# A change to a kernel

A Trainium2 kernel in raw Bass for eight cores. Each change is traced through the code before it is run; then its result is given, and at the end why.

## The inputs

From the reference program:

~~~python
kernel_name = 'mk_recurrent_d1_jaxref_1024_9c03bb'
def setup_inputs(seed: int = 0):
    np.random.seed(seed)
    _w = jnp.asarray
    def _L0_attn_setup():
        import jax, jax.numpy as jnp
        import numpy as np
        EMBED_DIM = 1024
        NUM_HEADS = 16
        HEAD_DIM = EMBED_DIM // NUM_HEADS
        BATCH = 2
        SEQ = 2048
        key = jax.random.key(seed)
        ks = jax.random.split(key, 9)
        f16 = jnp.float16
        def w(k):
            return (jax.random.normal(k, (EMBED_DIM, EMBED_DIM), dtype=jnp.float32) * 0.02).astype(f16)
        def b(k):
            return (jax.random.normal(k, (EMBED_DIM,), dtype=jnp.float32) * 0.02).astype(f16)
        hidden = (jax.random.normal(ks[0], (BATCH, SEQ, EMBED_DIM), dtype=jnp.float32) * 0.5).astype(f16)
        return {'hidden_states': hidden, 'wq': w(ks[1]), 'bq': b(ks[2]), 'wk': w(ks[3]), 'bk': b(ks[4]), 'wv': w(ks[5]), 'bv': b(ks[6]), 'wo': w(ks[7]), 'bo': b(ks[8])}
    _L0_attn_in = _L0_attn_setup()
    def _L0_ffn_setup():
        import jax, jax.numpy as jnp
        import numpy as np
        R = 64
        key = jax.random.key(seed)
        k1, k2, k3 = jax.random.split(key, 3)
        B, S, D_IN, D_OUT = (8, 4096, 1024, 1024)
        x = jax.random.normal(k1, (B, S, D_IN), dtype=jnp.float32)
        weight = jax.random.normal(k2, (D_OUT, D_IN), dtype=jnp.float32) * (1.0 / np.sqrt(D_IN))
        disha = jax.random.normal(k3, (R, D_OUT), dtype=jnp.float32) * 0.01
        return {'x': x, 'weight': weight, 'disha': disha}
    _L0_ffn_in = _L0_ffn_setup()
    _d = {
        "L0_attn_hidden_states": _L0_attn_in["hidden_states"],
        "L0_attn_wq": _L0_attn_in["wq"],
        "L0_attn_bq": _L0_attn_in["bq"],
        "L0_attn_wk": _L0_attn_in["wk"],
        "L0_attn_bk": _L0_attn_in["bk"],
        "L0_attn_wv": _L0_attn_in["wv"],
        "L0_attn_bv": _L0_attn_in["bv"],
        "L0_attn_wo": _L0_attn_in["wo"],
        "L0_attn_bo": _L0_attn_in["bo"],
        "L0_ffn_weight": _L0_ffn_in["weight"],
        "L0_ffn_disha": _L0_ffn_in["disha"],
    }
    _x0 = _d["L0_attn_hidden_states"]
    _d["L0_attn_hidden_states"] = jax.random.normal(jax.random.fold_in(jax.random.key(seed), 1), (8, 2048, 1024), dtype=_x0.dtype)
    del _x0
    return _d
~~~

## The kernel

This version passes the check below. Parts that the changes do not touch are left out, as marked.

~~~python
import numpy as np
import concourse.bass as bass
import concourse.mybir as mybir
from concourse.bass_utils import run_bass_kernel_spmd
from contextlib import ExitStack
F32 = mybir.dt.float32
F16 = mybir.dt.float16
AF = mybir.ActivationFunctionType
ALU = mybir.AluOpType
T, E, H, D = 2048, 1024, 16, 64
NP = 128
NTT = T // NP
ECH = E // NP
NTC = 4
NPAIR = H // 2
MM_US = 0.2155
EXP_SET = "natural_log_exp_and_others"
def batches():
    out, u = [], 0
    for tc in range(NTC):
        for p in range(NPAIR):
            for sc in range(0, 4 * tc + 4, 2):
                out.append((tc, p, [(u + i, sc + i, max(0, sc + i - 4 * tc) * NP) for i in range(2)]))
                u += 2
    return out
def fillers(tc):
    q = []
    n = 4 * (tc + 1)
    for p in range(1, NPAIR):
        q += [("K", tc, p), ("Q", tc, p)]
        if tc < 3:
            if 2 <= p <= 5:
                q.append(("T", n + p - 2))
            if p <= 4:
                q.append(("LN", n + p - 1))
        if tc == 0 and p >= 4:
            q += [("WEFF", 2 * p - 8), ("WEFF", 2 * p - 7)]
        if tc == 1 and p <= 4:
            q += [("WEFF", 2 * p + 6), ("WEFF", 2 * p + 7)]
        if (tc, p) in GATES:
            q.append(("GB",) + GATES[tc, p])
    if tc < 3:
        q += [("V", tt, h) for tt in range(n, n + 4) for h in range(2)]
        q += [("K", tc + 1, 0), ("Q", tc + 1, 0)]
        if (tc, 8) in GATES:
            q.append(("GB",) + GATES[tc, 8])
    else:
        q += [("GB", 14, 15), ("WO",), ("GAP", 40)]
        q += [("O", tt, h) for tt in range(12) for h in range(2)]
    return q
GATES = {(1, 5): (0, 1), (1, 8): (2, 3), (2, 2): (4, 5), (2, 5): (6, 7), (2, 8): (8, 9), (3, 3): (10, 11),
         (3, 7): (12, 13)}
WEIGHT = {"T": 2, "LN": 0, "WEFF": 0, "WO": 0, "GB": 4 * ECH}
BOUNDARY = 16
def weight(w):
    return w[1] if w[0] == "GAP" else WEIGHT.get(w[0], ECH)
def schedule():
    order, due, tiles = [], [], []
    now = [0.0]
    bs = batches()
    def later(us, *token):
        due.append((now[0] + us, len(due), token))
    burst = [False]
    def advance(us):
        now[0] += us
        for d in sorted(x for x in due if x[0] <= now[0]):
            if not (burst[0] and d[2][0] in ("LNR", "LNA", "XL")):
                due.remove(d)
                order.append(d[2])
    def tile(kind, *which):
        n = len(tiles)
        tiles.append((kind,) + which)
        return n
    def evict(n):
        kind = tiles[n][0]
        order.append(("EV", n) + tiles[n])
        if kind == "Q" and tiles[n][1] * 8 + tiles[n][2] + 3 < 32:
            order.append(("WQK", tiles[n][1] * 8 + tiles[n][2] + 3))
        if kind == "V" and tiles[n][1:] == (NTT - 1, 1):
            order.append(("BO",))
        if kind == "O":
            tt, h = tiles[n][1:]
            later(2.5, "ST", tt, h)
            if h == 1 and tt + 2 < 12:
                later(2.5, "XR", tt + 2)
            if (tt, h) == (3, 1):
                order.append(("XF",))
    def whole(kind, *which):
        n = tile(kind, *which)
        if kind == "T":
            order.append(("T", n) + which)
            advance(0.6)
        else:
            order.append(("MM", n, 0, ECH))
            advance(ECH * MM_US)
        evict(n)
    def ln(tt):
        order.append(("LNS", tt))
        later(2.5, "LNR", tt)
        later(4.0, "LNA", tt)
        if tt + 2 < NTT:
            later(5.5, "XL", tt + 2)
    for c in range(3):
        order.append(("WQK", c))
    order += [("LNS", 0), ("LNR", 0), ("LNS", 1), ("LNR", 1), ("LNA", 0)]
    for tt in range(4):
        n = tile("T", tt)
        order.append(("T", n, tt))
        evict(n)
        if tt < 2:
            order += [("LNS", tt + 2), ("LNR", tt + 2)]
        if tt < 3:
            order.append(("LNA", tt + 1))
        for h in range(2):
            whole("V", tt, h)
    for tt in (4, 5):
        order.append(("XL", tt))
    order += [("WL", 0), ("WL", 1)]
    whole("K", 0, 0)
    whole("Q", 0, 0)
    cur = [None, 0]
    def fill(q, count):
        done = 0
        while done < count and (q or cur[0] is not None):
            if cur[0] is None:
                w = q.pop(0)
                if w[0] == "LN":
                    ln(w[1])
                    continue
                if w[0] == "WEFF":
                    order.append(w)
                    if w[1] + 2 < 2 * ECH:
                        order.append(("WL", w[1] + 2))
                    continue
                if w[0] == "WO":
                    order.append(w)
                    continue
                if w[0] == "GAP":
                    done += w[1]
                    continue
                if w[0] == "T":
                    whole(*w)
                    done += 2
                    continue
                if w[0] == "GB":
                    order.append(("SILU",))
                    burst[0] = True
                    for tt in w[1:]:
                        for h in range(2):
                            whole("G", tt, h)
                    burst[0] = False
                    order.append(("EXP",))
                    done += 4 * ECH
                    continue
                cur[0], cur[1] = tile(*w), 0
            n, a = cur
            b = min(ECH, a + count - done)
            order.append(("MM", n, a, b))
            advance((b - a) * MM_US)
            done += b - a
            cur[1] = b
            if b == ECH:
                evict(n)
                cur[0] = None
        return done
    lag = []
    def values(b):
        tc, p, units = bs[b]
        order.append(("PV", b))
        advance(sum(2 * (512 - off) for _, _, off in units) / 2400)
        if units[1][1] == 4 * tc + 3:
            k = tc * 8 + p
            order.append(("LNK", k))
            if k < 31:
                later(2.2, "NRM", k)
            return True
        return False
    xb = [(tt, h) for tt in range(12, 16) for h in range(2)]
    for tc in range(NTC):
        q = fillers(tc)
        total = sum(weight(w) for w in q)
        columns = sum(1024 - u[0][2] - u[1][2] for c, _, u in bs if c == tc)
        seen = emitted = 0
        if tc == 3:
            order += [("XR", 0), ("XR", 1)]
        for b, (c, p, units) in enumerate(bs):
            if c != tc:
                continue
            if units[0][1] == 0:
                while p > 0 and any(w[0] in "KQ" and w[1:] == (tc, p) for w in q):
                    emitted += fill(q, ECH)
                if cur[0] is not None and tiles[cur[0]][0] in "KQ":
                    emitted += fill(q, ECH - cur[1])
            order += [("S", b), ("E", b, 0)]
            n = sum(512 - off for _, _, off in units)
            advance(n / 2400 + 0.2)
            lag.append(b)
            end = len(lag) > 2 and values(lag.pop(0))
            order.append(("E", b, 1))
            if tc == 3 and p >= 6 and units[0][1] % 4 == 2 and xb:
                order.append(("XB",) + xb.pop(0))
            seen += n
            want = max(total * seen // columns - emitted, BOUNDARY if end else 0)
            if want > 0:
                emitted += fill(q, want)
        emitted += fill(q, 10000)
    while lag:
        values(lag.pop(0))
    last = [tile("O", tt, h) for tt in range(12, 16) for h in range(2)]
    for n in last[:6]:
        order.append(("MM", n, 0, ECH - 1))
    order.append(("NRM", 31))
    for n in last[:6]:
        order.append(("MM", n, ECH - 1, ECH))
    for i, n in enumerate(last):
        if i >= 6:
            order.append(("MM", n, 0, ECH))
        order.append(("EV", n) + tiles[n])
        order.append(("ST",) + tiles[n][1:])
    advance(100.0)
    assert not due and not xb
    return order, tiles
def build_program():
    nc = bass.Bass("TRN2", target_bir_lowering=False)
    x_d = nc.dram_tensor("x", [T, E], F16, kind="ExternalInput").ap()
    wqk_d = nc.dram_tensor("wqk", [NPAIR, NP, 2 * ECH * NP], F16, kind="ExternalInput").ap()
    wv_d = nc.dram_tensor("wv", [2, NP, ECH, 512], F16, kind="ExternalInput").ap()
    wo_d = nc.dram_tensor("wo", [NP, ECH, E], F16, kind="ExternalInput").ap()
    wT_d = nc.dram_tensor("wT", [E, E], F32, kind="ExternalInput").ap()
    disha_d = nc.dram_tensor("disha", [64, E], F32, kind="ExternalInput").ap()
    bqk_d = nc.dram_tensor("bqk", [NP, 2 * ECH], F16, kind="ExternalInput").ap()
    bv_d = nc.dram_tensor("bv", [1, E], F16, kind="ExternalInput").ap()
    bo_d = nc.dram_tensor("bo", [1, E], F16, kind="ExternalInput").ap()
    tri_d = nc.dram_tensor("tri", [NP, NP], F16, kind="ExternalInput").ap()
    eye_d = nc.dram_tensor("eye", [NP, NP], F16, kind="ExternalInput").ap()
    out_d = nc.dram_tensor("out", [T, E], F32, kind="ExternalOutput").ap()
    base = (nc.sbuf_base + 31) // 32 * 32
    top = nc.sbuf_top
    used = 0
    def at(name, shape, dtype, off=None):
        nonlocal used
        per = int(np.prod(shape[1:])) * mybir.dt.size(dtype)
        if off is None:
            off = used
            used += (per + 31) // 32 * 32
        assert base + off + per <= top, (name, off, per, top - base)
        return nc.alloc_sbuf_tensor_at(name, shape, dtype, offset=base + off)
    KT = at("KT", [NP, ECH, T], F16)
    Vp = at("Vp", [NP, NTT, NPAIR, 192], F16)
    XG = at("XG", [NP, NTT + 1, ECH, NP], F16)
    o_QA = used
    QA = [at(f"QA{i}", [NP, ECH, 512], F16) for i in range(NTC - 1)]
# ... lines 253 to 255 left out
    wv = at("wv_sb", [NP, 2, ECH, 512], F16)
    wo = at("wo_sb", [NP, ECH, E], F16, o_weff)
    QA.append(at("QA3", [NP, ECH, 512], F16, o_wv))
    esb = [at(f"esb{i}", [NP, 512], F32, o_wv + 8192 + 2048 * i) for i in range(4)]
    o_wqk = used
    wqk = [at(f"wqk{i}", [NP, 2, ECH, NP], F16) for i in range(3)]
    o_PT = used
    PT = [at(f"PT{i}", [NP, 2, 512], F16) for i in range(6)]
    Rb = [at(f"Rb{i}", [NP, 512], F32) for i in range(2)]
    xin = [at(f"xin{i}", [NP, E], F16) for i in range(2)]
    o_xn = used
    xn = at("xn", [NP, E], F16)
    tmp = at("tmp", [NP, 512], F32, o_xn)
    tri = at("tri_sb", [NP, NP], F16)
    eye = at("eye_sb", [NP, NP], F16)
    o_bvo = used
    bvb = at("bvb", [NP, E], F16)
    bob = at("bob", [NP, E], F16, o_bvo)
# ... lines 274 to 288 left out
    ORDER, TILES = schedule()
    BS = batches()
    UNITS = [(u, tc, p, sc, off) for tc, p, units in BS for u, sc, off in units]
    masks = list(np.cumsum([1 if sc >= 4 * tc else 0 for _, tc, _, sc, _ in UNITS]))
    nth, seen = [], {}
    for t in TILES:
        nth.append(seen.get(t[0], 0))
        seen[t[0]] = nth[-1] + 1
    o_nth = {t[1:]: nth[n] for n, t in enumerate(TILES) if t[0] == "O"}
    tile_no = {t: n for n, t in enumerate(TILES)}
    def bank_of(n):
        k = n - (len(TILES) - 8)
        if k < 0 or k >= 6:
            return n % 2
        return (n % 2) if k < 2 else 2 + (k - 2)
    with ExitStack() as ctx:
        e = ctx.enter_context
        PSS = e(nc.psum_tensor("PSS", [NP, 4, 512], F32))
        PSO = e(nc.psum_tensor("PSO", [NP, 2, 512], F32))
        PSF = e(nc.psum_tensor("PSF", [NP, 2, 512], F32))
        sem = lambda n: e(nc.semaphore(n))
        s_eye, s_tri, s_bqk16, s_bv, s_bo, s_d2 = (sem(n) for n in ("s_eye", "s_tri", "s_bqk16", "s_bv", "s_bo", "s_d2"))
        s_wv = [sem(f"s_wv{i}") for i in range(2)]
        s_wo = sem("s_wo")
        s_wqk = [sem(f"s_wqk{i}") for i in range(3)]
        s_wt = [sem(f"s_wt{i}") for i in range(2)]
        s_xf = [sem(f"s_xf{i}") for i in range(4)]
        s_x = [sem(f"s_x{i}") for i in range(2)]
# ... lines 317 to 319 left out
        s_tile = sem("s_tile")
        s_ev = {k: sem(f"s_ev{k}") for k in "TVKQGO"}
        s_s, s_exp, s_mask, s_pv = sem("s_s"), sem("s_exp"), sem("s_mask"), sem("s_pv")
        s_lnl, s_rb, s_nrm = sem("s_lnl"), sem("s_rb"), sem("s_nrm")
        s_mul, s_add, s_addp, s_bog, s_xb = (sem(n) for n in ("s_mul", "s_add", "s_addp", "s_bog", "s_xb"))
        s_out = [sem(f"s_out{i}") for i in range(4)]
        s_outlast = sem("s_outlast")
        block = e(nc.Block())
        def ps(n):
            b = bank_of(n)
            return PSF[:, b, :] if b < 2 else PSS[:, b - 2, :]
        psT = [PSF.ap().bitcast(F16)[:, i, :] for i in range(2)]
        tri2 = bass.AP(tri.ap().tensor, tri.ap().offset, [list(tri.ap().ap[0]), [0, 2], [1, NP]])
        def out_buffer(m):
            return esb[m % 4] if m < 24 else elast[m - 24]
        def keys(tc, ec):
            return XG[:, 4 * tc + 1:4 * tc + 5, ec, :]
        @block.sync
        def sync_program(sp):
            sp.dma_start(out=xfirst[0][:], in_=x_d[0:NP, :]).then_inc(s_xf[0], 16)
            sp.dma_start(out=eye[:], in_=eye_d).then_inc(s_eye, 16)
            for tt in range(1, 3):
                sp.dma_start(out=xfirst[tt][:], in_=x_d[tt * NP:(tt + 1) * NP, :]).then_inc(s_xf[tt], 16)
            sp.dma_start(out=wv[:, 0], in_=wv_d[0]).then_inc(s_wv[0], 16)
            sp.dma_start(out=xfirst[3][:], in_=x_d[3 * NP:4 * NP, :]).then_inc(s_xf[3], 16)
            sp.dma_start(out=bvb[:], in_=bv_d.to_broadcast([NP, E])).then_inc(s_bv, 16)
            sp.dma_start(out=wv[:, 1], in_=wv_d[1]).then_inc(s_wv[1], 16)
            sp.dma_start(out=bqk16[:], in_=bqk_d).then_inc(s_bqk16, 16)
            sp.dma_start(out=tri[:], in_=tri_d).then_inc(s_tri, 16)
            for t in ORDER:
                if t[0] == "WQK":
                    c = t[1]
                    if c >= 3:
                        sp.wait_ge(s_tile, tile_no["Q", (c - 3) // 8, (c - 3) % 8] + 1)
                    sp.dma_start(out=wqk[c % 3][:], in_=wqk_d[c % 8].rearrange(
                        "p (a e o) -> p a e o", a=2, e=ECH)).then_inc(s_wqk[c % 3], 16)
                elif t[0] == "XL" and t[1] >= 4:
                    tt = t[1]
                    if tt >= 6:
                        sp.wait_ge(s_xn, tt - 1)
                    sp.dma_start(out=xin[tt % 2][:], in_=x_d[tt * NP:(tt + 1) * NP, :]).then_inc(s_x[tt % 2], 16)
                elif t[0] == "WL":
                    i, ec, h = t[1], t[1] // 2, t[1] % 2
# ... lines 363 to 369 left out
                elif t[0] == "BO":
                    sp.wait_ge(s_ev["V"], 2 * NTT)
                    sp.dma_start(out=bob[:], in_=bo_d.to_broadcast([NP, E])).then_inc(s_bo, 16)
                elif t[0] == "WO":
                    sp.wait_ge(s_tile, tile_no["G", NTT - 1, 1] + 1)
                    sp.dma_start(out=wo[:], in_=wo_d).then_inc(s_wo, 16)
                elif t[0] == "XR":
# ... lines 377 to 379 left out
                    else:
                        sp.wait_ge(s_add, 2 * tt - 2)
                    sp.dma_start(out=xin[tt % 2][:], in_=x_d[tt * NP:(tt + 1) * NP, :]).then_inc(s_x[tt % 2], 16)
                elif t[0] == "XF":
                    sp.wait_ge(s_tile, tile_no["O", 3, 1] + 1)
                    for i in range(4):
                        sp.dma_start(out=xlast[i][:], in_=x_d[(12 + i) * NP:(13 + i) * NP, :]).then_inc(s_xl, 16)
                elif t[0] == "ST":
                    _, tt, h = t
                    m = o_nth[tt, h]
                    if m >= 24 and m % 2 == 0:
                        sp.wait_ge(s_addp, (m - 24) // 2 + 1)
                    else:
                        sp.wait_ge(s_add, m + 1 if m < 24 else 24 + (m - 24) // 2 + 1)
                    sp.dma_start(out=out_d[tt * NP:(tt + 1) * NP, h * 512:(h + 1) * 512],
                                 in_=out_buffer(m)[:]).then_inc(s_out[m % 4] if m < 24 else s_outlast, 16)
            for i in range(4):
                sp.wait_ge(s_out[i], 16 * len(range(i, 24, 4)))
            sp.wait_ge(s_outlast, 16 * 8)
        @block.tensor
        def tensor_program(pe):
            pe.wait_ge(s_eye, 16)
            def bank_free(n):
                if n >= 2 and bank_of(n) < 2:
                    before = n - 2 if n < len(TILES) - 2 else n - 6
                    pe.wait_ge(s_ev[TILES[before][0]], nth[before] + 1)
            for t in ORDER:
                if t[0] == "T":
                    _, n, tt = t
                    pe.wait_ge(s_xn, tt + 1)
                    bank_free(n)
                    for j in range(ECH):
                        ins = pe.transpose(psT[n % 2][:, j * NP:(j + 1) * NP], xn[:, j * NP:(j + 1) * NP], eye[:])
                    ins.then_inc(s_tile, 1)
                elif t[0] == "MM":
                    _, n, a, b = t
                    kind, i, j = TILES[n]
                    if a == 0:
                        bank_free(n)
                        if kind == "V":
                            pe.wait_ge(s_ev["T"], i + 1)
                            pe.wait_ge(s_wv[j], 16)
                        elif kind in "KQ":
                            pe.wait_ge(s_ev["T"], 4 * i + 4)
                            pe.wait_ge(s_wqk[(8 * i + j) % 3], 16 * ((8 * i + j) // 3 + 1))
                        elif kind == "G":
                            pe.wait_ge(s_weff, 2 * ECH)
                        else:
                            pe.wait_ge(s_nrm, 8 * (i // 4) + 8 - (b < ECH and i >= 12))
                            pe.wait_ge(s_wo, 16)
                            if bank_of(n) >= 2:
                                pe.wait_ge(s_exp, len(UNITS))
                    elif kind == "O" and i >= 12:
                        pe.wait_ge(s_nrm, 32)
                    for ec in range(a, b):
                        if kind == "V":
# ... lines 436 to 445 left out
                    if b == ECH:
                        ins.then_inc(s_tile, 1)
                elif t[0] == "S":
                    tc, p, units = BS[t[1]]
                    if units[0][1] == 0:
                        pe.wait_ge(s_ev["K"], 8 * tc + p + 1)
                        pe.wait_ge(s_ev["Q"], 8 * tc + p + 1)
                    for i, (u, sc, off) in enumerate(units):
                        if u >= 2:
                            pe.wait_ge(s_exp, u - 1)
                        for h in range(2):
                            ins = pe.matmul(PSS[:, 2 * i + h, off:512],
# ... lines 458 to 460 left out
                elif t[0] == "PV":
                    tc, p, units = BS[t[1]]
                    for u, sc, off in units:
                        if sc >= 4 * tc:
                            pe.wait_ge(s_mask, int(masks[u]))
                        else:
                            pe.wait_ge(s_exp, u + 1)
                        if sc == 0 and u > 0:
                            pe.wait_ge(s_nrm, 8 * tc + p)
                        pe.wait_ge(s_ev["V"], 2 * sc + p // 4 + 1)
                        if u == 0:
                            pe.wait_ge(s_ones, 1)
                        first, last = sc == 0, sc == 4 * tc + 3
                        pe.matmul(PSO[:, 0, off:512], Vp[:, sc, p, 0:128], PT[u % 6][:, 0, off:512],
                                  start=first, stop=last)
                        pe.matmul(PSO[:, 1, off:512], Vp[:, sc, p, 64:192], PT[u % 6][:, 1, off:512],
                                  start=first, stop=last).then_inc(s_pv, 1)
        @block.vector
        def vector_program(dve):
            for t in ORDER:
                if t[0] == "LNS":
# ... lines 482 to 485 left out
                    else:
                        x = xin[tt % 2]
                        dve.wait_ge(s_x[tt % 2], 16 * (tt // 2 - 1))
                    if tt >= 2:
                        dve.wait_ge(s_mv, tt - 1)
# ... lines 491 to 496 left out
                elif t[0] == "LNA":
                    tt = t[1]
                    dve.wait_ge(s_rstd, tt + 1)
                    if tt >= 1:
                        dve.wait_ge(s_tile, tile_no["T", tt - 1] + 1)
                    x = xfirst[tt] if tt < 4 else xin[tt % 2]
                    dve.tensor_scalar(xn[:], x[:], mv[tt % 2][:, 0:1], rstd[tt % 2][:],
                                      ALU.subtract, ALU.mult).then_inc(s_xn, 1)
                elif t[0] == "WEFF":
                    ec, h = t[1] // 2, t[1] % 2
# ... lines 507 to 511 left out
                elif t[0] == "EV" and t[2] == "T" and t[3] >= 4:
                    _, n, _, tt = t
                    dve.wait_ge(s_tile, n + 1)
                    dve.tensor_copy(XG[:, tt + 1, :, :].rearrange("p a b -> p (a b)"), psT[n % 2]).then_inc(s_ev["T"], 1)
                elif t[0] == "EV" and t[2] == "V":
                    _, n, _, tt, h = t
                    if tt + h == 0:
                        dve.wait_ge(s_bv, 16)
                    dve.wait_ge(s_tile, n + 1)
                    v = Vp[:, tt, 4 * h:4 * h + 4, :]
                    v = bass.AP(v.tensor, v.offset, [list(v.ap[0]), [192, 4], [128, 2], [1, 64]])
                    dve.tensor_tensor(v, ps(n).rearrange("p (a b c) -> p a b c", a=4, b=2),
                                      bvb[:, h * 512:(h + 1) * 512].rearrange("p (a b c) -> p a b c", a=4, b=2),
                                      ALU.add).then_inc(s_ev["V"], 1)
                elif t[0] == "EV" and t[2] in "KQ":
                    _, n, kind, tc, p = t
                    if kind == "K" and tc + p == 0:
                        dve.wait_ge(s_bqk16, 16)
                        dve.tensor_copy(bqk[:], bqk16[:]).then_inc(s_cst, 1)
                        dve.wait_ge(s_cst, 1)
                    dve.wait_ge(s_tile, n + 1)
                    if kind == "K":
                        dve.tensor_scalar(KT[:, p, tc * 512:(tc + 1) * 512], ps(n), bqk[:, p:p + 1], None,
                                          ALU.add).then_inc(s_ev["K"], 1)
                    else:
                        if tc == 2 and p == 0:
                            dve.wait_ge(s_weff, 2 * ECH)
                        dve.tensor_scalar(QA[tc][:, p, :], ps(n), bqk[:, 8 + p:9 + p], None,
                                          ALU.add).then_inc(s_ev["Q"], 1)
                elif t[0] == "EV" and t[2] == "O":
                    _, n, _, tt, h = t
                    m = nth[n]
                    c = slice(h * 512, (h + 1) * 512)
                    g = XG[:, tt, 4 * h:4 * h + 4, :].rearrange("p a b -> p (a b)")
                    dve.wait_ge(s_tile, n + 1)
                    dve.wait_ge(s_ev["G"], 2 * tt + h + 1)
                    if m < 24:
                        if m == 0:
                            dve.wait_ge(s_bo, 16)
                        else:
                            dve.wait_ge(s_add, m)
                        dve.tensor_tensor(tmp[:], ps(n), bob[:, c], ALU.add).then_inc(s_ev["O"], 1)
                        dve.wait_ge(s_ev["O"], m + 1)
                        dve.tensor_tensor(tmp[:], tmp[:], g, ALU.mult).then_inc(s_mul, 1)
                        dve.wait_ge(s_mul, m + 1)
                        dve.wait_ge(s_x[tt % 2], 16 * (6 + tt // 2 + 1))
                        if m >= 4:
                            dve.wait_ge(s_out[m % 4], 16 * (m // 4))
                        dve.tensor_tensor(esb[m % 4][:], tmp[:], xin[tt % 2][:, c], ALU.add).then_inc(s_add, 1)
                    else:
                        if m == 30:
                            dve.wait_ge(s_addp, 1)
                            dve.wait_ge(s_add, 25)
                        t_m = tlast[(m - 24) % 6]
                        dve.tensor_tensor(t_m[:], ps(n), g, ALU.mult).then_inc(s_ev["O"], 1)
                        if m % 2 == 1:
                            dve.wait_ge(s_ev["O"], m + 1)
                            dve.wait_ge(s_xb, m - 23)
                            dve.tensor_tensor(out_buffer(m)[:], out_buffer(m)[:], t_m[:], ALU.add).then_inc(s_add, 1)
                elif t[0] == "NRM":
                    k = t[1]
                    tc, p = k // 8, k % 8
                    dve.wait_ge(s_rb, k + 1)
                    dve.tensor_tensor(QA[tc][0:64, p, :], PSO[0:64, 0, :], Rb[k % 2][0:64, :], ALU.mult)
                    dve.tensor_tensor(QA[tc][64:128, p, :], PSO[64:128, 1, :], Rb[k % 2][64:128, :],
                                      ALU.mult).then_inc(s_nrm, 1)
        @block.scalar
        def scalar_program(act):
            act.preload_act_table_set(EXP_SET)
            act.wait_ge(s_cst0, 1)
            for t in ORDER:
                if t[0] == "LNR":
                    tt = t[1]
                    act.wait_ge(s_mv, tt + 1)
                    if tt >= 2:
                        act.wait_ge(s_xn, tt - 1)
                    act.activation(lnv[tt % 2][:], mv[tt % 2][:, 1:2], AF.Ln, bias=epsc[:]).then_inc(s_ln, 1)
                    act.wait_ge(s_ln, tt + 1)
                    act.activation(rstd[tt % 2][:], lnv[tt % 2][:], AF.Exp, scale=-0.5).then_inc(s_rstd, 1)
                elif t[0] == "SILU":
                    act.preload_act_table(AF.Silu)
                elif t[0] == "EXP":
                    act.preload_act_table_set(EXP_SET)
                elif t[0] == "EV" and t[2] == "G":
                    _, n, _, tt, h = t
                    act.wait_ge(s_tile, n + 1)
                    g = XG[:, tt, 4 * h:4 * h + 4, :].rearrange("p a b -> p (a b)")
                    act.activation(g, ps(n), AF.Silu).then_inc(s_ev["G"], 1)
                elif t[0] == "EV" and t[2] == "T" and t[3] < 4:
                    _, n, _, tt = t
                    act.wait_ge(s_tile, n + 1)
                    act.activation(XG[:, tt + 1, :, :].rearrange("p a b -> p (a b)"), psT[n % 2],
                                   AF.Copy).then_inc(s_ev["T"], 1)
                elif t[0] == "E":
                    tc, p, units = BS[t[1]]
# ... lines 607 to 612 left out
                elif t[0] == "LNK":
# ... lines 614 to 618 left out
                    R = Rb[k % 2]
                    act.activation(R[0:64, :], PSO[64:128, 0, :], AF.Ln)
                    act.activation(R[64:128, :], PSO[0:64, 1, :], AF.Ln).then_inc(s_lnl, 1)
                    act.wait_ge(s_lnl, k + 1)
                    act.activation(R[:], R[:], AF.Exp, scale=-1.0).then_inc(s_rb, 1)
        @block.gpsimd
        def gpsimd_program(pool):
# ... lines 626 to 629 left out
            for t in ORDER:
                if t[0] == "S":
                    tc, p, units = BS[t[1]]
                    for u, sc, off in units:
                        if sc >= 4 * tc:
                            pool.wait_ge(s_exp, u + 1)
                            a = PT[u % 6][:, :, off:off + NP]
                            pool.tensor_tensor(a, a, tri2, ALU.mult).then_inc(s_mask, 1)
                elif t[0] == "XB":
                    _, tt, h = t
                    m = o_nth[tt, h]
                    c = slice(h * 512, (h + 1) * 512)
                    if m == 24:
                        pool.wait_ge(s_bo, 16)
                        pool.wait_ge(s_xl, 64)
                        pool.wait_ge(s_tile, tile_no["Q", 3, 7] + 1)
                    if m == 30:
                        pool.wait_ge(s_tile, tile_no["O", 7, 1] + 1)
                    pool.wait_ge(s_ev["G"], 2 * tt + h + 1)
                    g = XG[:, tt, 4 * h:4 * h + 4, :].rearrange("p a b -> p (a b)")
                    pool.tensor_tensor(out_buffer(m)[:], bob[:, c], g, ALU.mult).then_inc(s_bog, 1)
                    pool.wait_ge(s_bog, m - 23)
                    pool.tensor_tensor(out_buffer(m)[:], out_buffer(m)[:], xlast[tt - 12][:, c],
                                       ALU.add).then_inc(s_xb, 1)
                elif t[0] == "EV" and t[2] == "O":
                    _, n, _, tt, h = t
                    m = nth[n]
                    if m >= 24 and m % 2 == 0:
                        pool.wait_ge(s_ev["O"], m + 1)
                        pool.tensor_tensor(out_buffer(m)[:], out_buffer(m)[:], tlast[(m - 24) % 6][:],
                                           ALU.add).then_inc(s_addp, 1)
    return nc
def make_inputs(inputs):
    f16 = np.float16
    x = np.asarray(inputs["L0_attn_hidden_states"])
    wq = np.asarray(inputs["L0_attn_wq"])
    wk = np.asarray(inputs["L0_attn_wk"])
    wv = np.asarray(inputs["L0_attn_wv"])
# ... lines 668 to 673 left out
    disha = np.asarray(inputs["L0_ffn_disha"])
    def by_pair(a):
        return a.reshape(NPAIR, NP, ECH, NP).transpose(0, 3, 2, 1)
    def by_row(a):
        return np.ascontiguousarray(a.reshape(E, ECH, NP).transpose(2, 1, 0))
    common = dict(
        wqk=np.ascontiguousarray(np.stack([by_pair(wk), by_pair(wq)], axis=2)).reshape(NPAIR, NP, 2 * ECH * NP),
        wv=np.ascontiguousarray(by_row(wv).reshape(NP, ECH, 2, 512).transpose(2, 0, 1, 3)), wo=by_row(wo),
# ... lines 682 to 689 left out
    return [dict(x=np.ascontiguousarray(x[b]), **common) for b in range(8)]
def kernel(**inputs):
    in_maps = make_inputs(inputs)
    nc = build_program()
    res = run_bass_kernel_spmd(nc, in_maps, core_ids=list(range(8)))
    return np.stack([res.results[b]["out"] for b in range(8)], axis=0)
~~~

## The check

Each version is built for the chip and then run in the instruction-level simulator with its race detector on. The run must end, and the outputs must be finite and agree with the reference within bounds. A version can fail by a data race, a semaphore race, a deadlock, NaN or inf, wrong values, a read of memory that it has not written, or a refusal by the build. The simulator fills memory that was never written with NaN and refuses most reads of bytes that still belong to an earlier tile. The race detector takes semaphore waits and drains, with what follows from them, as order. Queue order serves between TensorE's matmuls and transposes, except in the row-tile case below; on another engine it does not order a compute instruction's write after an earlier compute instruction's read, whatever the distance. It also counts as data races, when nothing orders them, two engines on one PSUM bank and 32-partition quadrant, reads included; two matmuls from different row tiles of one tiling mode into one bank and quadrant; and two Pool instructions in which different Q7 cores both read or both write the same 16 partitions, the cores being counted from each operand's start partition. A wait on an engine's compute instruction covers its earlier compute instructions. Most reads of SBUF or PSUM bytes last written under another tensor's name are refused, padding included.

## Change 1, to the kernel above

~~~diff
--- before.py
+++ after.py
@@ -24,43 +24,33 @@
                 u += 2
     return out
 def fillers(tc):
-    q = []
-    n = 4 * (tc + 1)
-    for p in range(1, NPAIR):
-        q += [("K", tc, p), ("Q", tc, p)]
-        if tc < 3:
-            if 2 <= p <= 5:
-                q.append(("T", n + p - 2))
-            if p <= 4:
-                q.append(("LN", n + p - 1))
-        if tc == 0 and p >= 4:
-            q += [("WEFF", 2 * p - 8), ("WEFF", 2 * p - 7)]
-        if tc == 1 and p <= 4:
-            q += [("WEFF", 2 * p + 6), ("WEFF", 2 * p + 7)]
-        if (tc, p) in GATES:
-            q.append(("GB",) + GATES[tc, p])
-    if tc < 3:
-        q += [("V", tt, h) for tt in range(n, n + 4) for h in range(2)]
-        q += [("K", tc + 1, 0), ("Q", tc + 1, 0)]
-        if (tc, 8) in GATES:
-            q.append(("GB",) + GATES[tc, 8])
-    else:
-        q += [("GB", 14, 15), ("WO",), ("GAP", 40)]
-        q += [("O", tt, h) for tt in range(12) for h in range(2)]
+    n = 4 * tc
+    K = [[("K", t, p), ("Q", t, p)] for t in (tc, tc + 1) for p in range(NPAIR)]
+    v0, v1 = ([("V", tt, h) for tt in range(n, n + 4)] for h in range(2))
+    if tc == 3:
+        o = [("O", tt, h) for tt in range(12) for h in range(2)]
+        return [v0 + K[2][:1], K[2][1:] + K[3] + K[4][:1], K[4][1:] + K[5] + K[6] + K[7] + v1[:1], v1[1:3],
+                v1[3:] + o[:4], o[4:11], o[11:18], o[18:]]
+    q = [K[1] if tc == 0 else v0, K[2] + v1[:1], K[3] + v1[1:2], K[4] + v1[2:], K[5], K[6], K[7], K[8] + K[9]]
+    for i in range(4):
+        q[i].append(("LN", n + 4 + i))
+        q[i + 1].insert(1, ("T", n + 4 + i))
+    for i in range(16):
+        if i // 2 == 4 * tc + (i // 2) % 4:
+            q[(4 if tc == 0 else 0) + i // 2 % 4].append(("WEFF", i))
     return q
-GATES = {(1, 5): (0, 1), (1, 8): (2, 3), (2, 2): (4, 5), (2, 5): (6, 7), (2, 8): (8, 9), (3, 3): (10, 11),
-         (3, 7): (12, 13)}
-WEIGHT = {"T": 2, "LN": 0, "WEFF": 0, "WO": 0, "GB": 4 * ECH}
-BOUNDARY = 16
+GATES = {(1, 5): (0, 1), (1, 6): (2, 3), (1, 7): (4, 5), (2, 2): (6, 7), (2, 7): (8, 9), (3, 0): (10, 11),
+         (3, 2): (12, 13), (3, 3): (14, 15)}
+WEIGHT = {"T": 2, "LN": 0, "WEFF": 0}
 def weight(w):
-    return w[1] if w[0] == "GAP" else WEIGHT.get(w[0], ECH)
+    return WEIGHT.get(w[0], ECH)
 def schedule():
     order, due, tiles = [], [], []
     now = [0.0]
+    burst = [False]
     bs = batches()
     def later(us, *token):
         due.append((now[0] + us, len(due), token))
-    burst = [False]
     def advance(us):
         now[0] += us
         for d in sorted(x for x in due if x[0] <= now[0]):
@@ -80,9 +70,11 @@
             order.append(("BO",))
         if kind == "O":
             tt, h = tiles[n][1:]
-            later(2.5, "ST", tt, h)
+            wait = max([0.0] + [x[0] - now[0] for x in due if x[2][0] == "NRM"])
+            later(wait, "OM", n, tt, h)
+            later(wait + 2.2, "ST", tt, h)
             if h == 1 and tt + 2 < 12:
-                later(2.5, "XR", tt + 2)
+                later(wait + 2.2, "XR", tt + 2)
             if (tt, h) == (3, 1):
                 order.append(("XF",))
     def whole(kind, *which):
@@ -100,22 +92,17 @@
         later(4.0, "LNA", tt)
         if tt + 2 < NTT:
             later(5.5, "XL", tt + 2)
-    for c in range(3):
-        order.append(("WQK", c))
-    order += [("LNS", 0), ("LNR", 0), ("LNS", 1), ("LNR", 1), ("LNA", 0)]
+    order += [("LNS", 0), ("LNR", 0), ("LNA", 0), ("LNS", 1), ("LNR", 1), ("LNS", 2), ("LNR", 2)]
     for tt in range(4):
-        n = tile("T", tt)
-        order.append(("T", n, tt))
-        evict(n)
-        if tt < 2:
-            order += [("LNS", tt + 2), ("LNR", tt + 2)]
+        whole("T", tt)
         if tt < 3:
             order.append(("LNA", tt + 1))
-        for h in range(2):
-            whole("V", tt, h)
-    for tt in (4, 5):
-        order.append(("XL", tt))
-    order += [("WL", 0), ("WL", 1)]
+        if tt == 0:
+            order += [("LNS", 3), ("LNR", 3)]
+        if tt > 0:
+            whole("V", tt - 1, 0)
+    whole("V", 3, 0)
+    order += [("XL", 4), ("XL", 5), ("WL", 0), ("WL", 1)]
     whole("K", 0, 0)
     whole("Q", 0, 0)
     cur = [None, 0]
@@ -132,25 +119,9 @@
                     if w[1] + 2 < 2 * ECH:
                         order.append(("WL", w[1] + 2))
                     continue
-                if w[0] == "WO":
-                    order.append(w)
-                    continue
-                if w[0] == "GAP":
-                    done += w[1]
-                    continue
                 if w[0] == "T":
                     whole(*w)
                     done += 2
-                    continue
-                if w[0] == "GB":
-                    order.append(("SILU",))
-                    burst[0] = True
-                    for tt in w[1:]:
-                        for h in range(2):
-                            whole("G", tt, h)
-                    burst[0] = False
-                    order.append(("EXP",))
-                    done += 4 * ECH
                     continue
                 cur[0], cur[1] = tile(*w), 0
             n, a = cur
@@ -163,6 +134,23 @@
                 evict(n)
                 cur[0] = None
         return done
+    def gate(tts):
+        done = fill([], ECH)
+        order.append(("SILU",))
+        burst[0] = True
+        for tt in tts:
+            for h in range(2):
+                whole("G", tt, h)
+        burst[0] = False
+        order.append(("EXP",))
+        if tts == (14, 15):
+            order.append(("WO",))
+        return done
+    def needed(q, want):
+        done = 0
+        while any(w in q for w in want) or (cur[0] is not None and tiles[cur[0]] in want):
+            done += fill(q, ECH - cur[1] if cur[0] is not None else ECH)
+        return done
     lag = []
     def values(b):
         tc, p, units = bs[b]
@@ -172,52 +160,68 @@
             k = tc * 8 + p
             order.append(("LNK", k))
             if k < 31:
-                later(2.2, "NRM", k)
-            return True
-        return False
+                later(2.3, "NRM", k)
+            return tc, p
+        return None
     xb = [(tt, h) for tt in range(12, 16) for h in range(2)]
+    q, over = [], 0
     for tc in range(NTC):
-        q = fillers(tc)
-        total = sum(weight(w) for w in q)
-        columns = sum(1024 - u[0][2] - u[1][2] for c, _, u in bs if c == tc)
-        seen = emitted = 0
         if tc == 3:
             order += [("XR", 0), ("XR", 1)]
-        for b, (c, p, units) in enumerate(bs):
-            if c != tc:
-                continue
-            if units[0][1] == 0:
-                while p > 0 and any(w[0] in "KQ" and w[1:] == (tc, p) for w in q):
-                    emitted += fill(q, ECH)
-                if cur[0] is not None and tiles[cur[0]][0] in "KQ":
-                    emitted += fill(q, ECH - cur[1])
-            order += [("S", b), ("E", b, 0)]
-            n = sum(512 - off for _, _, off in units)
-            advance(n / 2400 + 0.2)
-            lag.append(b)
-            end = len(lag) > 2 and values(lag.pop(0))
-            order.append(("E", b, 1))
-            if tc == 3 and p >= 6 and units[0][1] % 4 == 2 and xb:
-                order.append(("XB",) + xb.pop(0))
-            seen += n
-            want = max(total * seen // columns - emitted, BOUNDARY if end else 0)
-            if want > 0:
-                emitted += fill(q, want)
-        emitted += fill(q, 10000)
-    while lag:
-        values(lag.pop(0))
+        slots = fillers(tc)
+        for p in range(NPAIR):
+            mine = [b for b, x in enumerate(bs) if x[:2] == (tc, p)]
+            over += needed(q, [("K", tc, p), ("Q", tc, p)])
+            q += slots[p]
+            quota = sum(weight(w) for w in slots[p]) - over
+            act = [sum(0.22 + 2 * (512 - off) * 0.83e-3 for _, _, off in bs[b][2]) for b in mine]
+            own = [sum(3 * (512 - off) / 2400 for _, _, off in bs[b][2]) + 0.2 for b in mine]
+            before = (tc, p - 1) if p else (tc - 1, 7)
+            if before not in GATES and before[0] >= 0:
+                act[1] += 2.0
+            level = (sum(own) + max(quota, 0) * MM_US) / sum(act)
+            share = [max(0.0, level * a - o) / MM_US for a, o in zip(act, own)]
+            scale = max(quota, 0) / sum(share)
+            due_by, emitted = 0.0, 0
+            for i, b in enumerate(mine):
+                units = bs[b][2]
+                order.extend([("S", b), ("E", b, 0)])
+                advance(sum(512 - off for _, _, off in units) / 2400 + 0.2)
+                lag.append(b)
+                end = None
+                if len(lag) > 2:
+                    c, r, old = bs[lag[0]]
+                    for u, sc, _ in old:
+                        emitted += needed(q, [("V", sc, r // 4)])
+                    end = values(lag.pop(0))
+                order.append(("E", b, 1))
+                if tc == 3 and p >= 6 and units[0][1] in ((2, 6, 10, 14) if p == 6 else (0, 2, 6, 8)):
+                    order.append(("XB",) + xb.pop(0))
+                if end in GATES:
+                    emitted += gate(GATES[end])
+                due_by += share[i] * scale
+                want = int(due_by + 0.5) - emitted
+                if want > 0:
+                    emitted += fill(q, want)
+            over = emitted - quota
+    fill(q, 10000)
+    assert not q
     last = [tile("O", tt, h) for tt in range(12, 16) for h in range(2)]
-    for n in last[:6]:
+    values(lag.pop(0))
+    for n in last[:2]:
+        order.append(("MM", n, 0, ECH - 1))
+    values(lag.pop(0))
+    for n in last[2:4]:
         order.append(("MM", n, 0, ECH - 1))
     order.append(("NRM", 31))
-    for n in last[:6]:
+    advance(100.0)
+    for n in last[:4]:
         order.append(("MM", n, ECH - 1, ECH))
     for i, n in enumerate(last):
-        if i >= 6:
+        if i >= 4:
             order.append(("MM", n, 0, ECH))
         order.append(("EV", n) + tiles[n])
         order.append(("ST",) + tiles[n][1:])
-    advance(100.0)
     assert not due and not xb
     return order, tiles
 def build_program():
@@ -263,9 +267,7 @@
     PT = [at(f"PT{i}", [NP, 2, 512], F16) for i in range(6)]
     Rb = [at(f"Rb{i}", [NP, 512], F32) for i in range(2)]
     xin = [at(f"xin{i}", [NP, E], F16) for i in range(2)]
-    o_xn = used
     xn = at("xn", [NP, E], F16)
-    tmp = at("tmp", [NP, 512], F32, o_xn)
     tri = at("tri_sb", [NP, NP], F16)
     eye = at("eye_sb", [NP, NP], F16)
     o_bvo = used
@@ -295,6 +297,8 @@
         nth.append(seen.get(t[0], 0))
         seen[t[0]] = nth[-1] + 1
     o_nth = {t[1:]: nth[n] for n, t in enumerate(TILES) if t[0] == "O"}
+    BY_DVE = [27, 31]
+    BY_POOL = [24, 25, 26, 28, 29, 30]
     tile_no = {t: n for n, t in enumerate(TILES)}
     def bank_of(n):
         k = n - (len(TILES) - 8)
@@ -343,14 +347,17 @@
             sp.dma_start(out=wv[:, 0], in_=wv_d[0]).then_inc(s_wv[0], 16)
             sp.dma_start(out=xfirst[3][:], in_=x_d[3 * NP:4 * NP, :]).then_inc(s_xf[3], 16)
             sp.dma_start(out=bvb[:], in_=bv_d.to_broadcast([NP, E])).then_inc(s_bv, 16)
-            sp.dma_start(out=wv[:, 1], in_=wv_d[1]).then_inc(s_wv[1], 16)
             sp.dma_start(out=bqk16[:], in_=bqk_d).then_inc(s_bqk16, 16)
             sp.dma_start(out=tri[:], in_=tri_d).then_inc(s_tri, 16)
+            for c in range(3):
+                sp.dma_start(out=wqk[c][:], in_=wqk_d[c].rearrange(
+                    "p (a e o) -> p a e o", a=2, e=ECH)).then_inc(s_wqk[c], 16)
+                if c == 1:
+                    sp.dma_start(out=wv[:, 1], in_=wv_d[1]).then_inc(s_wv[1], 16)
             for t in ORDER:
                 if t[0] == "WQK":
                     c = t[1]
-                    if c >= 3:
-                        sp.wait_ge(s_tile, tile_no["Q", (c - 3) // 8, (c - 3) % 8] + 1)
+                    sp.wait_ge(s_tile, tile_no["Q", (c - 3) // 8, (c - 3) % 8] + 1)
                     sp.dma_start(out=wqk[c % 3][:], in_=wqk_d[c % 8].rearrange(
                         "p (a e o) -> p a e o", a=2, e=ECH)).then_inc(s_wqk[c % 3], 16)
                 elif t[0] == "XL" and t[1] >= 4:
@@ -387,10 +394,12 @@
                 elif t[0] == "ST":
                     _, tt, h = t
                     m = o_nth[tt, h]
-                    if m >= 24 and m % 2 == 0:
-                        sp.wait_ge(s_addp, (m - 24) // 2 + 1)
+                    if m < 24:
+                        sp.wait_ge(s_add, m + 1)
+                    elif m in BY_DVE:
+                        sp.wait_ge(s_add, 24 + BY_DVE.index(m) + 1)
                     else:
-                        sp.wait_ge(s_add, m + 1 if m < 24 else 24 + (m - 24) // 2 + 1)
+                        sp.wait_ge(s_addp, BY_POOL.index(m) + 1)
                     sp.dma_start(out=out_d[tt * NP:(tt + 1) * NP, h * 512:(h + 1) * 512],
                                  in_=out_buffer(m)[:]).then_inc(s_out[m % 4] if m < 24 else s_outlast, 16)
             for i in range(4):
@@ -425,7 +434,7 @@
                         elif kind == "G":
                             pe.wait_ge(s_weff, 2 * ECH)
                         else:
-                            pe.wait_ge(s_nrm, 8 * (i // 4) + 8 - (b < ECH and i >= 12))
+                            pe.wait_ge(s_nrm, 8 * (i // 4) + 8 - (b < ECH))
                             pe.wait_ge(s_wo, 16)
                             if bank_of(n) >= 2:
                                 pe.wait_ge(s_exp, len(UNITS))
@@ -548,26 +557,28 @@
                     if m < 24:
                         if m == 0:
                             dve.wait_ge(s_bo, 16)
-                        else:
-                            dve.wait_ge(s_add, m)
-                        dve.tensor_tensor(tmp[:], ps(n), bob[:, c], ALU.add).then_inc(s_ev["O"], 1)
-                        dve.wait_ge(s_ev["O"], m + 1)
-                        dve.tensor_tensor(tmp[:], tmp[:], g, ALU.mult).then_inc(s_mul, 1)
-                        dve.wait_ge(s_mul, m + 1)
-                        dve.wait_ge(s_x[tt % 2], 16 * (6 + tt // 2 + 1))
                         if m >= 4:
                             dve.wait_ge(s_out[m % 4], 16 * (m // 4))
-                        dve.tensor_tensor(esb[m % 4][:], tmp[:], xin[tt % 2][:, c], ALU.add).then_inc(s_add, 1)
+                        dve.tensor_tensor(esb[m % 4][:], ps(n), bob[:, c], ALU.add).then_inc(s_ev["O"], 1)
                     else:
                         if m == 30:
-                            dve.wait_ge(s_addp, 1)
-                            dve.wait_ge(s_add, 25)
+                            dve.wait_ge(s_addp, 2)
                         t_m = tlast[(m - 24) % 6]
                         dve.tensor_tensor(t_m[:], ps(n), g, ALU.mult).then_inc(s_ev["O"], 1)
-                        if m % 2 == 1:
+                        if m in BY_DVE:
                             dve.wait_ge(s_ev["O"], m + 1)
                             dve.wait_ge(s_xb, m - 23)
                             dve.tensor_tensor(out_buffer(m)[:], out_buffer(m)[:], t_m[:], ALU.add).then_inc(s_add, 1)
+                elif t[0] == "OM":
+                    _, n, tt, h = t
+                    m = nth[n]
+                    c = slice(h * 512, (h + 1) * 512)
+                    g = XG[:, tt, 4 * h:4 * h + 4, :].rearrange("p a b -> p (a b)")
+                    dve.wait_ge(s_ev["O"], m + 1)
+                    dve.tensor_tensor(esb[m % 4][:], esb[m % 4][:], g, ALU.mult).then_inc(s_mul, 1)
+                    dve.wait_ge(s_mul, m + 1)
+                    dve.wait_ge(s_x[tt % 2], 16 * (6 + tt // 2 + 1))
+                    dve.tensor_tensor(esb[m % 4][:], esb[m % 4][:], xin[tt % 2][:, c], ALU.add).then_inc(s_add, 1)
                 elif t[0] == "NRM":
                     k = t[1]
                     tc, p = k // 8, k % 8
@@ -654,7 +665,7 @@
                 elif t[0] == "EV" and t[2] == "O":
                     _, n, _, tt, h = t
                     m = nth[n]
-                    if m >= 24 and m % 2 == 0:
+                    if m in BY_POOL:
                         pool.wait_ge(s_ev["O"], m + 1)
                         pool.tensor_tensor(out_buffer(m)[:], out_buffer(m)[:], tlast[(m - 24) % 6][:],
                                            ALU.add).then_inc(s_addp, 1)
~~~

### Trace

1. Hunks, in order.
 - `fillers` is rewritten into eight slots per tc. V(tt,0) and V(tt,1) become separate runs, produced in block tc itself. GB, WO and GAP leave the queue, and `GATES` and `WEIGHT` change.
 - `evict` for O: a new token `OM`, with ST and XR delayed after it.
 - Prologue: WQK tokens removed, new order of LNS/LNR/LNA/T, and only V(0..3,0) made there.
 - `fill` loses its GB, WO and GAP branches. `gate` and `needed` are added.
 - The main loop is reworked (slots per pair, quotas), and the tail is regrouped as 2+2+4 tiles.
 - `tmp` is removed, and `BY_DVE`/`BY_POOL` are added.
 - Sync: the first three wqk loads are direct, `wv[:, 1]` comes later, and the ST waits go by list.
 - PE: the O wait is `- (b < ECH)`.
 - DVE: the O path runs in esb, split between EV and OM. Pool: `m in BY_POOL`.

2. Prologue on DVE, ACT and PE. The order is LNS0, LNR0, LNA0, LNS1, LNR1, LNS2, LNR2, T0 with its eviction, LNA1, LNS3, LNR3. LNA1 waits `s_tile >= tile_no["T", 0] + 1`; T0 is tile 0 and needs, besides the opening wait on `s_eye`, only `s_xn >= 1`, which LNA0 gives. LNA0 needs `s_rstd >= 1` from LNR0, which stands earlier. mv[0], rewritten by LNS2, is read by LNA0, which stands before it on DVE. Part of the LNS block is left out, so its waits cannot be read here. No cycle appears in the printed waits.

3. V tile numbering. In `TILES` the prologue now gives T0, T1, V(0,0), T2, V(1,0), T3, V(2,0), V(3,0). Each V eviction does `.then_inc(s_ev["V"], 1)`, so after the prologue s_ev["V"] is 4, all of half 0. In the old code the prologue ran both halves for each tt, so V(tt,h) was eviction number 2·tt+h+1.

4. Who reads that count? PV has `pe.wait_ge(s_ev["V"], 2 * sc + p // 4 + 1)`, in a printed region that no hunk touches. The formula encodes the old interleaving. For p=0 the values are: sc=0 → 1, sc=1 → 3, sc=2 → 5, sc=3 → 7. Does the new order reach 7 before PE stands at that wait?

5. Batches in tc=0. `range(0, 4, 2)` gives two batches per pair: b=0 (p0, sc 0,1), b=1 (p0, sc 2,3), b=2 (p1, sc 0,1), b=3 (p1, sc 2,3). `lag` must exceed two entries, so PV(0) is emitted after S(2), and PV(1) after S(3).

6. Work queued up to PV(1). Slot 0 for tc=0 is `K[1]` plus LN 4: K(0,1), Q(0,1). Slot 1 is `K[2] + v1[:1]` with T 4 inserted and LN 5 appended: K(0,2), T4, Q(0,2), V(0,1). Slot 2, which holds V(1,1), is added by `q += slots[p]` only at p=2, after b=3. `needed(q, [("V", sc, r // 4)])` for r=0 asks for V(2,0) and V(3,0), which the prologue already made, so it emits nothing. No gate fires at tc=0, since `GATES` begins at (1, 5).

7. Result for PV(0): waits 1 and 3, against 4 evictions that precede it; it passes. For PV(1): at most V(0,1) can also have been emitted, so at most 5 V tiles precede it in PE's program. The sc=3 unit waits for 7. The sixth and seventh V tiles, V(1,1) and V(2,1), are MM tokens later in ORDER, on the same PE queue. If V(0,1) falls after PV(1), PE already stops at sc=2, which wants 5 against 4.

8. Can another engine raise the count? s_ev["V"] is incremented only by DVE's V eviction. That eviction does `dve.wait_ge(s_tile, n + 1)`, and s_tile for tile n comes from PE's last MM of that tile. PE is blocked ahead of those matmuls, so the wait can never be met. The cycle is PE(PV 1) → DVE eviction of V(1,1) → PE matmul of V(1,1). It depends on no timing.

9. Does PE reach that wait without an earlier stop or error? S(2) needs K and Q evictions 2; `needed(q, [("K", 0, 1), ("Q", 0, 1)])` puts them ahead. K(0,1) needs s_wqk[1] >= 16, now loaded directly before the ORDER loop. WQK(3) waits Q(0,0)'s tile, which is already past. S for u=2 and later wait `s_exp >= u - 1`; E(b,0) and E(b,1) are in ORDER around it, though their bodies are left out. `s_ones` and the mask waits were there before, and the Pool loop keeps S order. PV(1) does not wait on s_nrm, because sc is not 0.

10. Does the schedule itself finish in Python? `xb.pop(0)` runs for p=6 at 2, 6, 10, 14 and for p=7 at 0, 2, 6, 8: eight pops for eight entries. `lag` keeps two entries, which the tail takes with two `values` calls. WQK is emitted by Q evictions for c = 3..31, so tc·8+p+3 < 32 still covers each load. `fill([], ECH)` with `cur[0]` None returns 0. Nothing printed fails an assertion on these points.

11. Second place: wv. QA3 is placed at `o_wv`, with 8·512·2 = 8192 bytes, which is exactly wv[:, 0] if wv starts there (the line that sets `o_wv` is left out). Slot 7 of tc=2 is `K[8] + K[9]`, so Q(3,0) and Q(3,1) are evicted into QA3 before V(12..15,0), now in slot 0 of tc=3, read wv half 0. Formerly those V tiles stood in tc=2 ahead of K(3,0). On that placement V would read Q's bytes under another tensor's name. It is a further fault, but met far later.

12. O path: EV writes esb[m % 4] after `s_out[m % 4]`. OM waits `s_ev["O"]`, then s_mul, then s_x before the add. This chain holds: each same-engine read follows a wait on the writer, which the Trainium skill's VectorE page demands because its DRAIN does not make a read-after-write safe. With m >= 24, BY_DVE [27, 31] and BY_POOL [24, 25, 26, 28, 29, 30] agree with the ST indices. For m=30, tlast slot 0 was read by Pool for m=24, and `s_addp >= 2` covers it.

13. Weighing. The wv overlay (11) would come in tc=3. The V count (4 to 8) stops PE at the second PV batch of tc=0 on every schedule, and DVE, ACT and sync then starve behind it. The forecast is a deadlock, with PE waiting for s_ev["V"] >= 7 (or already for 5).

Verdict before the run: it deadlocks (chance of passing: 3 in 100).

### Result

The version deadlocked.

~~~text
DeadlockException: Deadlock detected!
simulate(): machine quiescent with 5 timeline(s) still parked — deadlock:
  Core 0: PE waits for DVE, DVE waits for PE.
  Core 0: PE is stuck at I-517 (EventSemaphore, just before kernel.py:483): s_evV (Sem132) is 4 and must be >= 5. DVE I-4646 (TensorTensor, kernel.py:532) would add 1, but comes 13 instructions after I-4633, where DVE is stuck; 27 more instructions would add to it.
  Core 0: DVE is stuck at I-4633 (EventSemaphore, just before kernel.py:543): s_tile (Sem130) is 12 and must be >= 13. PE I-524 (Matmult, kernel.py:454) would add 1, but comes 7 instructions after I-517, where PE is stuck; 163 more instructions would add to it.
  Core 0: PL is stuck at I-6654 (EventSemaphore, just before kernel.py:648): s_exp (Sem138) is 7 and must be >= 8. ACT I-5372 (Activation, kernel.py:622) would add 1, but comes 7 instructions after I-5365, where ACT is stuck; 312 more instructions would add to it.
  Core 0: ACT is stuck at I-5365 (EventSemaphore, just before kernel.py:631): s_pv (Sem140) is 2 and must be >= 4. PE I-519 (Matmult, kernel.py:485) would add 1, but comes 2 instructions after I-517, where PE is stuck; 317 more instructions would add to it.
  Core 0: SP is stuck at I-138 (EventSemaphore, just before kernel.py:361): s_tile (Sem130) is 12 and must be >= 15. PE I-524 (Matmult, kernel.py:454) would add 1, but comes 7 instructions after I-517, where PE is stuck; 163 more instructions would add to it.
~~~

## Trying a fix

Steps 3 to 8: PE at I-517 wants s_evV 5 against 4. PV must wait for its own tile's eviction number, from `nth`. The same order slips recur: `fill` can emit T4 before LNA 4, and Q(3,0) likely overlays `wv` half 0 early (step 11).

~~~diff
--- before.py
+++ after.py
@@ -30,7 +30,8 @@
     if tc == 3:
         o = [("O", tt, h) for tt in range(12) for h in range(2)]
-        return [v0 + K[2][:1], K[2][1:] + K[3] + K[4][:1], K[4][1:] + K[5] + K[6] + K[7] + v1[:1], v1[1:3],
+        return [K[2][:1], K[2][1:] + K[3] + K[4][:1], K[4][1:] + K[5] + K[6] + K[7] + v1[:1], v1[1:3],
                 v1[3:] + o[:4], o[4:11], o[11:18], o[18:]]
-    q = [K[1] if tc == 0 else v0, K[2] + v1[:1], K[3] + v1[1:2], K[4] + v1[2:], K[5], K[6], K[7], K[8] + K[9]]
+    q = [K[1] if tc == 0 else v0, K[2] + v1[:1], K[3] + v1[1:2], K[4] + v1[2:], K[5], K[6], K[7],
+         [("V", tt, 0) for tt in range(12, 16) if tc == 2] + K[8] + K[9]]
     for i in range(4):
         q[i].append(("LN", n + 4 + i))
@@ -121,4 +122,5 @@
                     continue
                 if w[0] == "T":
+                    advance(max([0.0] + [x[0] - now[0] + 0.01 for x in due if x[2] == ("LNA", w[1])]))
                     whole(*w)
                     done += 2
@@ -477,5 +479,5 @@
                         if sc == 0 and u > 0:
                             pe.wait_ge(s_nrm, 8 * tc + p)
-                        pe.wait_ge(s_ev["V"], 2 * sc + p // 4 + 1)
+                        pe.wait_ge(s_ev["V"], nth[tile_no["V", sc, p // 4]] + 1)
                         if u == 0:
                             pe.wait_ge(s_ones, 1)
~~~

PV now counts evictions in tile order, and `needed` has put each V tile ahead. LN 4 to T4 spans about 2.4 µs of the schedule's clock against 4.0 for LNA 4, so DVE would have stopped at T4's eviction; the added advance emits LNA first. V(12..15,0) now precede Q(3,0), so QA3 overwrites only dead weights. Moving them changes quotas and shifts due tokens; an ordering slip in the `OM` chain or a left-out overlay remains the main risk. Chance of passing: 77 in 100.

The patched version passed the check.

The run confirms that the patched version ends with agreeing values; it was not run on a chip. The PV hunk cures the fault: the wait now counts the tile's real rank. No run tested the `LNA` and V-order hunks alone, and the latter guesses at the left-out `o_wv` line. Given up: V(12..15,0) in slot 0 of tc=3. The added `advance` can also bring other due tokens forward.

## Why change 1 failed

The deciding rule, in the code and the message, is that a wait never ends when its missing count depends on work behind it on its own queue. Before the change the tiles were made in the order that the formula encodes, `for h in range(2)` inside each tt, so rank and formula agreed. A chip would hang too: the Trainium skill's page on hangs names unsatisfiable semaphore waits.

The trace in hindsight. The forecast of a deadlock was right, and steps 4 to 8 decided it. Steps 6 and 7 left open whether V(0,1) precedes PV(1); the result settles that it does not, so PE stops at 5 and never reaches the wait for 7. The supplier it lacks first is therefore V(0,1), not the V(1,1) that step 8 names.

Step 11 rests on the left-out line that sets `o_wv`, and its fault was not run; in the patched version those V tiles stand ahead of K(3,0) and Q(3,0). The trace did not follow T4 against `LNA` 4: on the code as printed, DVE would have reached T4's eviction before the token that feeds T4. That fault lay behind the first and was not run either. Step 2 could not see all LNS waits, nor step 9 the E bodies; this stop depended on neither.

To carry over. When a change reorders the producers of a counting semaphore, recompute every wait that turns an item's indices into a count, even where the wait's own line is untouched. Count how many increments can precede the first few waits. Where tokens are released by a modelled clock, check also that no producer's token falls behind a token at which its own engine waits for that producer's consumer.
